# A change to a kernel

A Trainium2 kernel in raw Bass. Each change is traced through the code before it is run; then its result is given, and at the end why.

## The inputs

From the reference program:

~~~python
kernel_name = 'mk_perceiver_d1_seqx_r4_c18f9a'
~~~

The reference program's inputs, by name, type and shape:

~~~text
x: float32 [32, 64, 256]
ctx_1024: float32 [32, 1601, 256]
L0_xattn_W_Q: float32 [256, 256]
L0_xattn_b_Q: float32 [256]
L0_xattn_W_K: float32 [256, 256]
L0_xattn_b_K: float32 [256]
L0_xattn_W_V: float32 [256, 256]
L0_xattn_b_V: float32 [256]
L0_xattn_W_O: float32 [256, 256]
L0_xattn_b_O: float32 [256]
L0_attn_Win: float32 [256, 1024]
L0_attn_bin: float32 [1024]
L0_attn_Wx: float32 [512, 48]
L0_attn_bx: float32 [48]
L0_attn_Wdt: float32 [16, 512]
L0_attn_bdt: float32 [512]
L0_attn_A_log: float32 [512, 16]
L0_attn_Dp: float32 [512]
L0_attn_Wout: float32 [512, 256]
L0_attn_bout: float32 [256]
L0_ffn_router_w: float32 [8, 256]
L0_ffn_router_b: float32 [8]
L0_ffn_w1: float32 [8, 1024, 256]
L0_ffn_b1: float32 [8, 1024]
L0_ffn_w2: float32 [8, 256, 1024]
L0_ffn_b2: float32 [8, 256]
~~~

## The kernel

This version passes the check below. Parts that the changes do not touch are left out, as marked.

~~~python
import concourse.bass as bass
from concourse import mybir
from contextlib import ExitStack
F32 = mybir.dt.float32
F32R = mybir.dt.float32r
ACT = mybir.ActivationFunctionType
ALU = mybir.AluOpType
AX = mybir.AxisListType.X
P = 128
BATCH, LATENTS, DIM = 32, 64, 256
KEYS = 1601
TOK = BATCH * LATENTS
TT = TOK // P
KD = DIM // P
HEADS, HD = 16, 16
HPM = P // HD
GROUPS, HPG = HEADS // 4, 4
# ... lines 18 to 27 left out
BANK = 512
EPS = 1e-5
INNER, STATE, RANK = 512, 16, 16
KI = INNER // P
EXPERTS, FF = 8, 1024
KF = FF // P
TILES = [(s, min(P, KEYS - s)) for s in range(0, KEYS, P)]
CHUNK_TILES = [[0, 1, 2], [3, 4, 5], [6, 7, 8], [9, 10, 11, 12]]
CHUNKS = [(tiles[0] * P, min(KEYS, (tiles[-1] + 1) * P) - tiles[0] * P) for tiles in CHUNK_TILES]
LONGEST = 450
NT = len(TILES)
KEYS_EVEN = KEYS + KEYS % 2
VW = HD + 1
class Names:
    pass
def even(n):
    return n + n % 2
def column_tiles(v):
    return v.rearrange("(m p) -> p m", p=P)
LN_GROUPS = TOK // BANK
GT = TT // LN_GROUPS
def nothing(engine, g):
# ... lines 50 to 56 stand in the diff
        mean_var = ctx.enter_context(nc.sbuf_tensor(f"{tag}_mean_var", [P, TT, 2], F32))
        rstd = ctx.enter_context(nc.sbuf_tensor(f"{tag}_rstd", [P, TT], F32))
        banks = [ctx.enter_context(nc.psum_tensor(f"{tag}_T{i}", [P, BANK], F32)) for i in range(TURNED)]
        stats_ready = ctx.enter_context(nc.semaphore(f"{tag}_stats_ready"))
        var_ready = ctx.enter_context(nc.semaphore(f"{tag}_var_ready"))
# ... lines 62 to 65 left out
        copied = ctx.enter_context(nc.semaphore(f"{tag}_copied"))
        block = ctx.enter_context(nc.Block())
        if sp_start is not None:
            @block.sync
            def _(sp):
                sp_start(sp)
        if pool_start is not None:
            @block.gpsimd
            def _(pool):
                pool_start(pool)
        @block.vector
        def _(dve):
# ... lines 78 to 86 left out
            def normalize(g):
                part = rstd[:, g * GT:(g + 1) * GT]
# ... lines 89 to 91 left out
                for t in range(g * GT, (g + 1) * GT):
                    nc.vector.tensor_scalar(xn[:, t, :], x_tok[:, t, :], mean_var[:, t, 0:1], rstd[:, t:t + 1],
                                            ALU.subtract, ALU.mult).then_inc(normed, 1)
            for g in range(LN_GROUPS):
# ... lines 96 to 101 stand in the diff
                pe.wait_ge(normed, (g + 1) * GT)
                for k in range(KD):
                    n = g * KD + k
                    if n >= TURNED:
                        pe.wait_ge(copied, n + 1 - TURNED)
# ... lines 107 to 123 left out
        def _(act):
# ... lines 125 to 127 left out
            def copy(g):
                for k in range(KD):
                    n = g * KD + k
                    act.wait_ge(transposed, n + 1)
                    if by_steps:
                        first = g * (BANK // LATENTS)
# ... lines 134 to 136 left out
                    else:
                        nc.scalar.copy(xn_T[:, k, g * BANK:(g + 1) * BANK], banks[n % TURNED][:, :]).then_inc(copied, 1)
            for g in range(LN_GROUPS):
                act_before(act, g)
# ... lines 141 to 184 stand in the diff
            pool.wait_ge(mask_made, 1)
            nc.gpsimd.affine_select(out=tile_mask[:, :], in_=tile_mask[:, :], compare_op=ALU.is_ge,
# ... lines 187 to 190 left out
                                    fill=0.0, base=HD - 1, pattern=[[HD, HPM]], channel_multiplier=-1) \
                .then_inc(mask_made, 1)
# ... lines 193 to 232 stand in the diff
def values_unit(*tiles):
    return [("v", tiles)]
def maxima(c, first, last):
# ... lines 236 to 252 left out
UNITS = [unit for tiles, before, after in PAIRS_OF_TILES for unit in sum(before, []) + after]
# ... lines 254 to 260 left out
for tiles, before, after in PAIRS_OF_TILES:
# ... lines 262 to 270 left out
COPIED_KINDS = ("v",)
CREDIT = 2
STORE_CREDIT = 16
def attention(nc, d, s, batches=BATCH):
    with ExitStack() as ctx:
        def sb(name, shape, dt=F32):
            return ctx.enter_context(nc.sbuf_tensor(name, shape, dt))
        def sem(name):
            return ctx.enter_context(nc.semaphore(name))
# ... lines 280 to 293 left out
        probs = [sb(f"probs{i}", [P, HEADS * LATENTS]) for i in range(2)]
        mixed = [sb(f"mixed{i}", [P, 4 * LATENTS]) for i in range(2)]
# ... lines 296 to 302 stand in the diff
        unit_evacuated = sem("unit_evacuated")
        unit_copied = sem("unit_copied")
# ... lines 305 to 314 left out
        block = ctx.enter_context(nc.Block())
        NC = len(CHUNKS)
        def wait_evacuated(engine, b, u):
            copied = UNITS[u][0] in COPIED_KINDS
            of_engine = [i for i in range(NU) if (UNITS[i][0] in COPIED_KINDS) == copied]
            engine.wait_ge(unit_copied if copied else unit_evacuated, b * len(of_engine) + of_engine.index(u) + 1)
# ... lines 321 to 333 stand in the diff
        def _(pool):
            def mask_queries(b, par, tokens):
                if not isinstance(b, int) or b >= 1:
# ... lines 337 to 345 left out
                shape = [P, KD, HPG, LATENTS]
# ... lines 347 to 366 left out
            for b in range(1, batches):
                prepare(b, b % 2, more=b + 1 < batches)
        @block.vector
# ... lines 370 to 376 stand in the diff
                    .then_inc(hi_split, 1)
            def unit(b, par, u):
# ... lines 379 to 399 left out
                else:
                    shape = [P, 4, P]
# ... lines 402 to 572 left out
def attention_memory(nc, ctx):
    def sb(name, shape, dt=F32):
        return ctx.enter_context(nc.sbuf_tensor(name, shape, dt))
    s = Names()
    s.queries, s.head_mask, s.bk = sb("queries", [P, KD, TOK]), sb("head_mask", [P, HPG]), sb("bk", [P, KD])
    s.one = sb("one", [P, 1])
    s.wk_hi, s.wk_lo = sb("wk_hi", [P, KD, DIM], F32R), sb("wk_lo", [P, KD, DIM], F32R)
# ... lines 580 to 585 stand in the diff
        def sb(name, shape, dt=F32):
            return ctx.enter_context(nc.sbuf_tensor(name, shape, dt))
        def sem(name):
            return ctx.enter_context(nc.semaphore(name))
        G = HEADS // 4
# ... lines 591 to 594 left out
        mixed = sb("mixed_b", [P, BATCH, G, LATENTS])
# ... lines 596 to 598 left out
        wo = sb("wo", [P, G, DIM])
        bv = sb("bv", [P, G])
        bo = sb("bo", [P, DIM])
        spread = [ctx.enter_context(nc.psum_tensor(f"o_spread{i}", [P, PAIR, G * LATENTS], F32)) for i in range(SPREAD_RING)]
        outs = [ctx.enter_context(nc.psum_tensor(f"o_outs{i}", [P, BANK], F32)) for i in range(OUTS_RING)]
        loaded, cleared, sums_loaded = sem("o_loaded"), sem("o_cleared"), sem("o_sums_loaded")
        mixed_loaded = [sem(f"mixed_loaded{c}") for c in range(TOK // BANK)]
        row_of_made = sem("row_of_made")
        inverted, spread_done, divided, biased = (
            sem("o_inverted"), sem("o_spread_done"), sem("o_divided"), sem("o_biased"))
        projected, added, bias_added = sem("o_projected"), sem("o_added"), sem("o_bias_added")
        NCH = TOK // BANK
        def sp_start(sp):
            sp.dma_start(inverse[:, :], d.mixed.rearrange("b (j i) n -> b j i n", i=32)[:, :, HD, :]
                         .rearrange("b j n -> (b j) n")).then_inc(sums_loaded, 16)
            for c in range(NCH):
                batches = slice(c * CB, (c + 1) * CB)
                sp.dma_start(mixed[:, batches, :, :].rearrange("p b g l -> p b (g l)"),
                             d.mixed.rearrange("b p n -> p b n")[:, batches, :]).then_inc(mixed_loaded[c], 16)
            load_ssm_weights(sp, d, s)
        def add_values_bias(act, c):
            act.wait_ge(divided, CT * (c + 1))
            for g in range(G):
                part = mixed_T[:, g, c * BANK:(c + 1) * BANK]
                nc.scalar.activation(part, part, ACT.Identity, bias=bv[:, g:g + 1]).then_inc(biased, 1)
        def act_start(act):
            act.dma_start(bo[:, :], d.b_O.rearrange("(a n) -> a n", a=1).to_broadcast([P, DIM])).then_inc(loaded, 16)
            act.wait_ge(cleared, 2)
            for j in range(4):
                rows = slice(32 * j, 32 * j + HD)
                act.dma_start(wo[rows, :, :], d.W_O.rearrange("(g c e) n -> c e g n", c=4, e=HD)[j]) \
                    .then_inc(loaded, 16)
                act.dma_start(bv[rows, :], d.b_V.rearrange("(g c e) -> c e g", c=4, e=HD)[j],
                              allow_slow_non_contiguous=True).then_inc(loaded, 16)
# ... lines 633 to 639 left out
        def pool_start(pool):
            clear_ssm_weights(nc, pool, s)
            nc.gpsimd.memset(wo[:, :, :], 0.0).then_inc(cleared, 1)
            nc.gpsimd.memset(bv[:, :], 0.0).then_inc(cleared, 1)
            nc.gpsimd.memset(row_of[:, :, :], 0.0).then_inc(row_of_made, 1)
            pool.wait_ge(row_of_made, 1)
            nc.gpsimd.affine_select(out=row_of[:, :, :], in_=row_of[:, :, :], compare_op=ALU.not_equal, fill=1.0,
                                    base=0, pattern=[[-1, P], [0, 32]], channel_multiplier=1) \
                .then_inc(row_of_made, 1)
            pool.wait_ge(loaded, 16 * 9)
            nc.gpsimd.tensor_tensor(s.x_tok[:, :, :], s.x_tok[:, :, :],
                                    bo[:, :].rearrange("p (a n) -> p a n", a=1).to_broadcast([P, TT, DIM]), ALU.add) \
                .then_inc(bias_added, 1)
# ... lines 653 to 671 left out
        def pe_before(pe, c):
            if c == 0:
# ... lines 674 to 676 left out
                pe.wait_ge(loaded, 16 * 9)
            if c + 1 < NCH:
                spread_inverses(pe, c + 1)
            project(pe, c)
        def divide(dve, c):
            dve.wait_ge(mixed_loaded[c], 16)
            for t in range(CT * c, CT * (c + 1)):
                dve.wait_ge(spread_done, t + 1)
                nc.vector.tensor_tensor(
                    mixed_T[:, :, t * P:(t + 1) * P].rearrange("p g (b l) -> p b g l", l=LATENTS),
                    mixed[:, PAIR * t:PAIR * (t + 1), :, :],
                    spread[t % SPREAD_RING][:, :, :].rearrange("p b (g l) -> p b g l", l=LATENTS), ALU.mult) \
                    .then_inc(divided, 1)
        def dve_before(dve, c):
            if c == 0:
                dve.wait_ge(sums_loaded, 16)
                nc.vector.reciprocal(inverse[:, :], inverse[:, :]).then_inc(inverted, 1)
                divide(dve, 0)
            if c + 1 < NCH:
                divide(dve, c + 1)
            dve.wait_ge(bias_added, 1)
            for t in range(CT * c, CT * (c + 1)):
                dve.wait_ge(projected, t + 1)
                nc.vector.tensor_tensor(s.x_tok[:, t, :], s.x_tok[:, t, :], outs[t % OUTS_RING][:, 0:DIM], ALU.add) \
                    .then_inc(added, 1)
            dve.wait_ge(added, CT * (c + 1))
# ... lines 703 to 708 left out
    def sb(name, shape):
        return ctx.enter_context(nc.sbuf_tensor(name, shape, F32))
# ... lines 711 to 735 left out
def ssm_projections(nc, d, s, xn_T):
    with ExitStack() as ctx:
        def sb(name, shape, dt=F32):
            return ctx.enter_context(nc.sbuf_tensor(name, shape, dt))
        def sem(name):
            return ctx.enter_context(nc.semaphore(name))
        BANKS, RING, ZRING = 8, 6, 4
# ... lines 743 to 748 left out
        banks = [ctx.enter_context(nc.psum_tensor(f"s_bank{i}", [P, BANK], F32)) for i in range(BANKS)]
# ... lines 750 to 756 left out
        block = ctx.enter_context(nc.Block())
# ... lines 758 to 778 left out
        def _(pool):
            for n in range(TT):
                pool.wait_ge(rounded, n + 1)
                nc.gpsimd.tensor_tensor(lost[n % RING][:, :], s.steps[:, n, 0, :], lost[n % RING][:, :],
                                        ALU.subtract).then_inc(lost_ready, 1)
# ... lines 784 to 899 left out
STEPS = LATENTS
TILE_STEPS = P // BATCH
NQ = P // BATCH
NG = STATE // NQ
def of_steps(d):
    return d.results[0:4 * TOK, :].rearrange("(r a) n -> r (a n)", a=4)
def ssm_scan(nc, d, s):
    with ExitStack() as ctx:
        def sb(name, shape, dt=F32):
# ... lines 909 to 922 stand in the diff
        z = [sb(f"zg{i}", [P, KI, P]) for i in range(2)]
        a_rep = s.a_rep
# ... lines 925 to 939 stand in the diff
        block = ctx.enter_context(nc.Block())
        @block.sync
        def _(sp):
# ... lines 943 to 947 left out
            for t in range(STEPS):
                if t >= LOADS:
                    sp.wait_ge(added, 2 * (t - LOADS) + 2)
                rows = of_steps(d)[t * BATCH:(t + 1) * BATCH, :]
                for q in range(NQ):
                    sp.dma_start(steps_in[t % LOADS][BATCH * q:BATCH * (q + 1), :, :].rearrange("p i n -> p (i n)"),
                                 rows).then_inc(steps_loaded[t % LOADS], 16)
                if t == 0:
# ... lines 956 to 965 stand in the diff
                    sp.dma_start(s.bout[:, :], d.bout.rearrange("(a n) -> a n", a=1).to_broadcast([P, DIM])) \
# ... lines 967 to 984 left out
        def _(pool):
            pool.wait_ge(a_made, NG)
            for t in range(1, STEPS):
                pool.wait_ge(steps_loaded[t % LOADS], 16 * NQ * (t // LOADS + 1))
                for i in range(2):
# ... lines 990 to 998 stand in the diff
            for g in range(NG):
# ... lines 1000 to 1006 stand in the diff
                act.wait_ge(added, 2 * t + i + 1)
                if t >= HS:
                    act.wait_ge(steps_summed, (t - HS) // TILE_STEPS + 1)
                nc.scalar.copy(h[t % HS][:, 2 * i:2 * i + 2, :], state[i][:, :, :]).then_inc(h_copied, 1)
# ... lines 1011 to 1020 left out
        def _(dve):
            for g in range(NG):
# ... lines 1023 to 1048 stand in the diff
                dve.wait_ge(h_copied, 2 * (t - 1) + i + 1)
                nc.vector.tensor_tensor(state[i][:, :, :], decay[u % DS][:, :, :], state[i][:, :, :], ALU.mult) \
                    .then_inc(kept_done, 1)
            def copy_steps(n):
                dve.wait_ge(steps_summed, n + 1)
                if n >= 2:
                    dve.wait_ge(y_summed, n - 1)
                nc.vector.tensor_copy(part[n % 2][:, :], y_steps[n % 2][:, :]).then_inc(steps_copied, 1)
# ... lines 1057 to 1083 stand in the diff
            gate(TT - 2)
            gate(TT - 1)
        @block.tensor
        def _(pe):
# ... lines 1088 to 1093 left out
            def add(t, i):
                if t == 0:
                    pe.wait_ge(a_made, NG)
                else:
# ... lines 1098 to 1107 stand in the diff
            def sum_states(n, g):
                if g == 0:
                    pe.wait_ge(c_diag_done, TILE_STEPS * (n + 1))
# ... lines 1111 to 1113 left out
                for i in range(TILE_STEPS):
                    t = n * TILE_STEPS + i
                    last = nc.tensor.matmul(y_steps[n % 2][BATCH * i:BATCH * (i + 1), :], c_diag[t % CS][:, g, :],
                                            h[t % HS][:, g, :], start=(g == 0), stop=(g == NG - 1),
                                            skip_group_check=True)
# ... lines 1119 to 1131 stand in the diff
            pe.wait_ge(skip_made, KI)
            for t in range(STEPS):
                add(t, 0)
                add(t, 1)
                n, step = divmod(t, TILE_STEPS)
# ... lines 1137 to 1150 left out
def ssm_output(nc, d, s, xn, xn_T, logits_bank):
    with ExitStack() as ctx:
        RING = 3
        banks = [ctx.enter_context(nc.psum_tensor(f"out_bank{i}", [P, BANK], F32)) for i in range(RING)]
        rw = ctx.enter_context(nc.sbuf_tensor("rw", [P, KD, EXPERTS], F32))
        rw_loaded = ctx.enter_context(nc.semaphore("rw_loaded"))
        projected = ctx.enter_context(nc.semaphore("out_projected"))
        added = ctx.enter_context(nc.semaphore("out_added"))
        bias_added = ctx.enter_context(nc.semaphore("out_bias_added"))
        def sp_start(sp):
            sp.dma_start(rw[:, :, :], d.router_w_T.rearrange("(k p) e -> p k e", p=P)).then_inc(rw_loaded, 16)
        def pool_start(pool):
            for t in range(TT):
                nc.gpsimd.tensor_tensor(s.x_tok[:, t, :], s.x_tok[:, t, :], s.bout[:, :], ALU.add) \
                    .then_inc(bias_added, 1)
# ... lines 1166 to 1173 left out
        def pe_after(pe, g):
            pe.wait_ge(rw_loaded, 16)
            for t in range(g * GT, (g + 1) * GT):
                for k in range(KD):
                    nc.tensor.matmul(logits_bank[:, t * EXPERTS:(t + 1) * EXPERTS], xn_T[:, k, t * P:(t + 1) * P],
                                     rw[:, k, :], start=(k == 0), stop=(k == KD - 1))
        def dve_before(dve, g):
            for t in range(g * GT, (g + 1) * GT):
                dve.wait_ge(bias_added, t + 1)
                dve.wait_ge(projected, t + 1)
                nc.vector.tensor_tensor(s.x_tok[:, t, :], s.x_tok[:, t, :], banks[t % RING][:, 0:DIM], ALU.add) \
                    .then_inc(added, 1)
            dve.wait_ge(added, (g + 1) * GT)
# ... lines 1187 to 1190 left out
ST = SLOTS // P
# ... lines 1192 to 1196 left out
        def sb(name, shape, dt=F32):
            return ctx.enter_context(nc.sbuf_tensor(name, shape, dt))
        def sem(name):
            return ctx.enter_context(nc.semaphore(name))
# ... lines 1201 to 1211 left out
        before = sb("before", [P, TT, E, E])
# ... lines 1213 to 1242 left out
        loaded = sem("r_loaded")
# ... lines 1244 to 1247 left out
        step = sem("r_step")
# ... lines 1249 to 1252 left out
        block = ctx.enter_context(nc.Block())
        @block.sync
        def _(sp):
            sp.dma_start(rb[:, :], d.router_b.rearrange("(a e) -> a e", a=1).to_broadcast([P, E])).then_inc(loaded, 16)
            for i in range(2):
                sp.dma_start(d.rows[0:2 * TOK, :].rearrange("(t i p) n -> p t i n", p=P, i=2)[:, :, i, :], xn[:, :, :]) \
                    .then_inc(rows_stored, 16)
            sp.wait_ge(zeros_made, 1)
            sp.dma_start(d.rows[2 * TOK:2 * TOK + P, :], zeros[:, :]).then_inc(rows_stored, 16)
            sp.dma_start(s.b1_all[:, :, :], d.b1_T.rearrange("e p k -> p e k")).then_inc(s.biases_loaded, 16)
            sp.dma_start(s.b2_all[:, :, :], d.b2.rearrange("(a e) n -> a e n", a=1).to_broadcast([P, EXPERTS, DIM])) \
                .then_inc(s.biases_loaded, 16)
            sp.wait_ge(blocks_known, 1)
            load_weights(sp, d, s, 0, 0)
            sp.wait_ge(rows_stored, 48)
# ... lines 1268 to 1307 left out
        def _(act):
            act.wait_ge(shifted, 1)
            nc.scalar.activation(coef[:, :, :], coef[:, :, :], ACT.Exp).then_inc(exped, 1)
# ... lines 1311 to 1407 left out
        def sb(name, shape, dt=F32):
            return ctx.enter_context(nc.sbuf_tensor(name, shape, dt))
        def sem(name):
            return ctx.enter_context(nc.semaphore(name))
# ... lines 1412 to 1419 left out
        rows = [sb(f"rows{i}", [P, ST, DIM]) for i in range(2)]
# ... lines 1421 to 1439 left out
        down_done, y_done = sem("down_done"), sem("y_done2")
        block = ctx.enter_context(nc.Block())
# ... lines 1442 to 1445 left out
        def _(sp):
            def load(j, par, more):
                if isinstance(j, int) and j == 0:
                    return
                at_least(sp, w1_split, j - 1)
                at_least(sp, w2_split, j - 1)
                load_weights(sp, d, s, j, par)
            each_block(sp, load)
# ... lines 1454 to 1596 left out
            turn(0, 0)
            each_block(pe, compute)
def combine(nc, d, s):
    with ExitStack() as ctx:
# ... lines 1601 to 1607 stand in the diff
        def _(sp):
            for g in range(LN_GROUPS):
                sp.dma_start(fetched[g][:, :, :, :].rearrange("p t i n -> p (t i) n"),
                             results[:, 2 * g * GT:2 * (g + 1) * GT, :]) \
                    .then_inc(fetched_sem[g], 16)
            for g in range(LN_GROUPS):
                sp.wait_ge(added, 2 * GT * (g + 1))
# ... lines 1615 to 1622 stand in the diff
                dve.wait_ge(fetched_sem[g], 16)
                for i in range(2):
                    if i > 0:
                        dve.wait_ge(added, 2 * GT * g + GT)
                    for t in range(GT):
                        x = s.x_tok[:, g * GT + t, :]
                        nc.vector.scalar_tensor_tensor(x, fetched[g][:, t, i, :],
                                                       s.weight[:, i, g * GT + t:g * GT + t + 1], x,
                                                       ALU.mult, ALU.add).then_inc(added, 1)
def perceiver(nc, d):
    with ExitStack() as ctx:
# ... lines 1634 to 1651 stand in the diff
        s.block_expert = sb("block_expert", [P, BLOCKS], U32)
        with ExitStack() as inner:
            s.a, s.dp = inner.enter_context(nc.sbuf_tensor("a", [P, KI, STATE], F32)), \
                inner.enter_context(nc.sbuf_tensor("dp", [P, KI], F32))
            ssm_weights(nc, inner, s)
            xn_T = inner.enter_context(nc.sbuf_tensor("xn_T", [P, KD, TOK], F32))
            attention_output(nc, d, s, xn, xn_T)
            s.xs = inner.enter_context(nc.sbuf_tensor("xs", [P, KI, TOK], F32))
# ... lines 1660 to 1696 left out
def build(nc, shapes):
    def array(name):
        return nc.dram_tensor(f"in_{name}", shapes[name], F32, kind="ExternalInput").ap()
    d = Names()
    d.x, d.ctx_T = array("x"), array("ctx_T")
    d.W_Q, d.b_Q, d.W_K, d.b_K = array("W_Q"), array("b_Q"), array("W_K"), array("b_K")
    d.W_V, d.b_V, d.W_O, d.b_O = array("W_V"), array("b_V"), array("W_O"), array("b_O")
# ... lines 1704 to 1708 left out
    d.mixed = nc.dram_tensor("scratch_mixed", (BATCH, P, DIM), F32).ap()
    d.z = nc.dram_tensor("scratch_z", (KI, P, TOK), F32).ap()
    d.bc = nc.dram_tensor("scratch_bc", (2, STATE, TOK), F32).ap()
    d.rows = nc.dram_tensor("scratch_rows", (2 * TOK + P, DIM), F32).ap()
# ... lines 1713 to 1723 left out
~~~

## The check

Each version is built for the chip and then run in the instruction-level simulator with its race detector on. The run must end, and the outputs must be finite and agree with the reference within bounds. A version can fail by a data race, a semaphore race, a deadlock, NaN or inf, wrong values, a read of memory that it has not written, or a refusal by the build. The simulator fills memory that was never written with NaN and refuses most reads of bytes that still belong to an earlier tile.

## Change 1, to the kernel above

~~~diff
--- before.py
+++ after.py
@@ -50,7 +50,7 @@
     pass
 def normalize_and_transpose(nc, tag, x_tok, xn, xn_T, ident, sp_start=None, pool_start=None,
                             pe_before=nothing, act_before=nothing, dve_before=nothing, pe_after=nothing,
-                            by_steps=False):
+                            act_after=nothing, dve_end=None, by_steps=False):
     with ExitStack() as ctx:
         TURNED = 3
         stats = ctx.enter_context(nc.sbuf_tensor(f"{tag}_stats", [P, TT, 6], F32))
@@ -96,6 +96,8 @@
                 dve_before(dve, g)
                 statistics(g)
                 normalize(g)
+            if dve_end is not None:
+                dve_end(dve)
         @block.tensor
         def _(pe):
             def turn(g):
@@ -141,44 +143,52 @@
                 root(g)
                 if g >= 1:
                     copy(g - 1)
+                if g >= 2:
+                    act_after(act, g - 2)
             copy(LN_GROUPS - 1)
+            act_after(act, LN_GROUPS - 2)
+            act_after(act, LN_GROUPS - 1)
 def load_constants(nc, d, s):
     with ExitStack() as ctx:
-        loaded = ctx.enter_context(nc.semaphore("constants_loaded"))
         filled = ctx.enter_context(nc.semaphore("constants_filled"))
         block = ctx.enter_context(nc.Block())
         @block.sync
         def _(sp):
-            sp.dma_start(s.x_tok[:, :, :], d.x.rearrange("(t p) d -> p t d", p=P)).then_inc(loaded, 16)
-            sp.wait_ge(loaded, 16)
+            def load_x(g):
+                tiles = slice(g * GT, (g + 1) * GT)
+                sp.dma_start(s.x_tok[:, tiles, :], d.x.rearrange("(t p) d -> p t d", p=P)[:, tiles, :]) \
+                    .then_inc(s.x_loaded[g], 16)
+            load_x(0)
+            load_x(1)
+            sp.dma_start(s.wq[:, :, :], d.W_Q.rearrange("(k p) n -> p k n", p=P)).then_inc(s.q_loaded, 16)
+            sp.dma_start(s.bq[:, :], column_tiles(d.b_Q), allow_slow_non_contiguous=True).then_inc(s.q_loaded, 16)
+            load_x(2)
+            load_x(3)
+            for dst, src in ((s.wk, d.W_K), (s.wv, d.W_V)):
+                sp.dma_start(dst[:, :, :], src.rearrange("(k p) n -> p k n", p=P)).then_inc(s.kv_loaded, 16)
+            sp.dma_start(s.bk[:, :], column_tiles(d.b_K), allow_slow_non_contiguous=True).then_inc(s.kv_loaded, 16)
+            for c in range(2):
+                load_context(sp, d, s, 0, c)
         @block.gpsimd
         def _(pool):
             nc.gpsimd.memset(s.ident[:, :], 0.0).then_inc(filled, 1)
             pool.wait_ge(filled, 1)
             nc.gpsimd.affine_select(out=s.ident[:, :], in_=s.ident[:, :], compare_op=ALU.not_equal, fill=1.0,
                                     base=0, pattern=[[-1, P]], channel_multiplier=1).then_inc(filled, 1)
-def project_queries(nc, d, s, xn_T):
+def load_context(sp, d, s, b, c):
+    start, size = CHUNKS[c]
+    sp.dma_start(s.ctx_whole[c % 2][:, :, 0:size],
+                 d.ctx_T[bass.ds(b, 1), :, start:start + size]
+                 .rearrange("a (k p) s -> p (a k) s", p=P)).then_inc(s.ctx_loaded[c % 2], 16)
+def normalize_and_project_queries(nc, d, s, xn, xn_T):
     with ExitStack() as ctx:
-        wq = ctx.enter_context(nc.sbuf_tensor("wq", [P, KD, DIM], F32))
-        wk = ctx.enter_context(nc.sbuf_tensor("wk", [P, KD, DIM], F32))
-        wv = ctx.enter_context(nc.sbuf_tensor("wv", [P, KD, DIM], F32))
-        bq = ctx.enter_context(nc.sbuf_tensor("bq", [P, KD], F32))
         tile_mask = ctx.enter_context(nc.sbuf_tensor("tile_mask", [P, HPM], F32))
         banks = [ctx.enter_context(nc.psum_tensor(f"q_bank{i}", [P, BANK], F32)) for i in range(4)]
-        loaded = ctx.enter_context(nc.semaphore("q_loaded"))
         mask_made = ctx.enter_context(nc.semaphore("mask_made"))
         hi_made = ctx.enter_context(nc.semaphore("weights_hi_made"))
         projected = ctx.enter_context(nc.semaphore("q_projected"))
         copied = ctx.enter_context(nc.semaphore("q_copied"))
-        block = ctx.enter_context(nc.Block())
-        @block.sync
-        def _(sp):
-            for dst, src in ((wq, d.W_Q), (wk, d.W_K), (wv, d.W_V)):
-                sp.dma_start(dst[:, :, :], src.rearrange("(k p) n -> p k n", p=P)).then_inc(loaded, 16)
-            sp.dma_start(bq[:, :], column_tiles(d.b_Q), allow_slow_non_contiguous=True).then_inc(loaded, 16)
-            sp.dma_start(s.bk[:, :], column_tiles(d.b_K), allow_slow_non_contiguous=True).then_inc(loaded, 16)
-        @block.gpsimd
-        def _(pool):
+        def pool_start(pool):
             nc.gpsimd.memset(s.one[:, :], 1.0)
             nc.gpsimd.memset(s.ctx_whole[(len(CHUNKS) - 1) % 2][:, :, CHUNKS[-1][1]:LONGEST], 0.0)
             nc.gpsimd.memset(tile_mask[:, :], 1.0).then_inc(mask_made, 1)
@@ -193,40 +203,40 @@
             pool.wait_ge(mask_made, 3)
             nc.gpsimd.tensor_tensor(s.head_mask[:, :], tile_mask[:, 0:HPG], tile_mask[:, HPG:HPM], ALU.add) \
                 .then_inc(mask_made, 1)
-        @block.vector
-        def _(dve):
-            dve.wait_ge(loaded, 80)
-            nc.vector.tensor_copy(s.wk_hi[:, :, :], wk[:, :, :]).then_inc(hi_made, 1)
-            nc.vector.tensor_copy(s.wv_hi[:, :, :], wv[:, :, :]).then_inc(hi_made, 1)
+        def dve_before(dve, g):
+            dve.wait_ge(s.x_loaded[g], 16)
+        def dve_end(dve):
+            dve.wait_ge(s.kv_loaded, 48)
+            nc.vector.tensor_copy(s.wk_hi[:, :, :], s.wk[:, :, :]).then_inc(hi_made, 1)
+            nc.vector.tensor_copy(s.wv_hi[:, :, :], s.wv[:, :, :]).then_inc(hi_made, 1)
             dve.wait_ge(hi_made, 2)
-            for lo, whole, hi in ((s.wk_lo, wk, s.wk_hi), (s.wv_lo, wv, s.wv_hi)):
+            for lo, whole, hi in ((s.wk_lo, s.wk, s.wk_hi), (s.wv_lo, s.wv, s.wv_hi)):
                 nc.vector.tensor_tensor(lo[:, :, :], whole[:, :, :], hi[:, :, :].bitcast(F32), ALU.subtract) \
                     .then_inc(hi_made, 1)
             for v in s.values:
                 nc.vector.memset(v[:, :, :, HD:VW], 1.0)
-        @block.tensor
-        def _(pe):
-            pe.wait_ge(loaded, 80)
-            n = 0
+        def pe_after(pe, c):
+            if c == 0:
+                pe.wait_ge(s.q_loaded, 32)
             for m in range(KD):
-                for c in range(TOK // BANK):
-                    if n >= 4:
-                        pe.wait_ge(copied, n - 3)
-                    for k in range(KD):
-                        last = nc.tensor.matmul(banks[n % 4][:, :], wq[:, k, m * P:(m + 1) * P],
-                                                xn_T[:, k, c * BANK:(c + 1) * BANK],
-                                                start=(k == 0), stop=(k == KD - 1))
-                    last.then_inc(projected, 1)
-                    n += 1
-        @block.scalar
-        def _(act):
-            n = 0
+                n = c * KD + m
+                if n >= 4:
+                    pe.wait_ge(copied, n - 3)
+                for k in range(KD):
+                    last = nc.tensor.matmul(banks[n % 4][:, :], s.wq[:, k, m * P:(m + 1) * P],
+                                            xn_T[:, k, c * BANK:(c + 1) * BANK],
+                                            start=(k == 0), stop=(k == KD - 1))
+                last.then_inc(projected, 1)
+        def act_after(act, c):
+            if c == 0:
+                act.wait_ge(s.q_loaded, 32)
             for m in range(KD):
-                for c in range(TOK // BANK):
-                    act.wait_ge(projected, n + 1)
-                    nc.scalar.activation(s.queries[:, m, c * BANK:(c + 1) * BANK], banks[n % 4][:, :],
-                                         ACT.Identity, bias=bq[:, m:m + 1]).then_inc(copied, 1)
-                    n += 1
+                n = c * KD + m
+                act.wait_ge(projected, n + 1)
+                nc.scalar.activation(s.queries[:, m, c * BANK:(c + 1) * BANK], banks[n % 4][:, :],
+                                     ACT.Identity, bias=s.bq[:, m:m + 1]).then_inc(copied, 1)
+        normalize_and_transpose(nc, "ln1", s.x_tok, xn, xn_T, s.ident, pool_start=pool_start, dve_before=dve_before,
+                                dve_end=dve_end, pe_after=pe_after, act_after=act_after)
 PAIRS = [0, 2, 1, 3, 4, 6, 5, 7]
 def keys_unit(m, c):
     return [("k", m, c)]
@@ -296,7 +306,6 @@
         work = [ctx.enter_context(nc.psum_tensor(f"work{i}", [P, BANK], F32)) for i in range(WORK_BANKS)]
         scores = [ctx.enter_context(nc.psum_tensor(f"scores{i}", [P, KD * BANK], F32)) for i in range(2)]
         acc = ctx.enter_context(nc.psum_tensor("acc", [P, BANK], F32))
-        ctx_loaded = [sem(f"ctx_loaded{i}") for i in range(2)]
         hi_split = sem("hi_split")
         lo_split = sem("lo_split")
         unit_done = sem("unit_done")
@@ -321,13 +330,11 @@
         @block.sync
         def _(sp):
             def load(b):
-                for c, (start, size) in enumerate(CHUNKS):
+                for c in range(NC):
                     g = b * NC + c
-                    if not isinstance(b, int) or g >= 2:
+                    if g >= 2:
                         sp.wait_ge(lo_split, g - 1)
-                    sp.dma_start(s.ctx_whole[c % 2][:, :, 0:size],
-                                 d.ctx_T[bass.ds(b, 1), :, start:start + size]
-                                 .rearrange("a (k p) s -> p (a k) s", p=P)).then_inc(ctx_loaded[c % 2], 16)
+                        load_context(sp, d, s, b, c)
             for b in range(batches):
                 load(b)
         @block.gpsimd
@@ -370,7 +377,7 @@
         def _(dve):
             def split(b, c):
                 n = even(CHUNKS[c][1])
-                dve.wait_ge(ctx_loaded[c % 2], (b * (NC // 2) + c // 2 + 1) * 16)
+                dve.wait_ge(s.ctx_loaded[c % 2], (b * (NC // 2) + c // 2 + 1) * 16)
                 if not isinstance(b, int) or b >= 1:
                     dve.wait_ge(unit_done, (b - 1) * NU + LAST_OF_CHUNK[c] + 1)
                 nc.vector.tensor_copy(ctx_hi[c][:, :, 0:n], s.ctx_whole[c % 2][:, :, 0:n]) \
@@ -580,6 +587,7 @@
     s.wv_hi, s.wv_lo = sb("wv_hi", [P, KD, DIM], F32R), sb("wv_lo", [P, KD, DIM], F32R)
     s.ctx_whole = [sb(f"ctx_whole{i}", [P, KD, LONGEST]) for i in range(2)]
     s.values = [sb(f"values{i}", [P, NT, HEADS, VW]) for i in range(2)]
+    s.ctx_loaded = [ctx.enter_context(nc.semaphore(f"ctx_loaded{i}")) for i in range(2)]
     return s
 def attention_output(nc, d, s, xn, xn_T):
     with ExitStack() as ctx:
@@ -909,14 +917,15 @@
             return ctx.enter_context(nc.sbuf_tensor(name, shape, dt))
         def sem(name):
             return ctx.enter_context(nc.semaphore(name))
+        DVE_FEATURES = 192
+        POOL_FEATURES = INNER - DVE_FEATURES
         LOADS, DS, CS, BS, HS = 6, 4, 12, 3, 8
-        b_of = [sb(f"b_of{i}", [P, NQ, STEPS]) for i in range(2)]
+        b_of = sb("b_of", [P, 2, NQ, STEPS])
         c_of = sb("c_of", [P, NG, STEPS])
-        same_batch = sb("same_batch", [P, BATCH])
         skip = sb("skip", [P, KI, P])
         a_wide = sb("a_wide", [P, NG, INNER])
         steps_in = [sb(f"steps_in{i}", [P, 2, INNER]) for i in range(LOADS)]
-        b_diag = [[sb(f"b_diag{n}_{i}", [P, NQ, BATCH]) for i in range(2)] for n in range(BS)]
+        b_diag = [sb(f"b_diag{i}", [P, 2, NQ, BATCH]) for i in range(BS)]
         c_diag = [sb(f"c_diag{i}", [P, NG, BATCH]) for i in range(CS)]
         decay = [sb(f"decay{i}", [P, 2, INNER]) for i in range(DS)]
         part = [sb(f"y_tokens{i}", [P, INNER]) for i in range(2)]
@@ -925,15 +934,18 @@
         h = s.h + [sb(f"h{i}", [P, NG, INNER])[:, :, :] for i in range(HS - len(s.h))]
         state = [ctx.enter_context(nc.psum_tensor(f"state{i}", [P, 2, INNER], F32)) for i in range(2)]
         y_steps = [ctx.enter_context(nc.psum_tensor(f"y_steps{i}", [P, INNER], F32)) for i in range(2)]
-        y = [ctx.enter_context(nc.psum_tensor(f"y{i}", [P, KI, P], F32)) for i in range(2)]
+        y = ctx.enter_context(nc.psum_tensor("y", [P, KI, P], F32))
+        fixed = ctx.enter_context(nc.psum_tensor("fixed", [P, BANK], F32))
+        same_batch = fixed[:, 2 * DVE_FEATURES:2 * DVE_FEATURES + BATCH]
+        a_rest = fixed[:, 0:2 * DVE_FEATURES].rearrange("p (g n) -> p g n", g=2)
         b_cleared, bc_loaded, wout_loaded = sem("b_cleared"), sem("bc_loaded"), sem("wout_loaded")
         x_stored, x_turned = sem("x_stored"), sem("x_turned")
         steps_loaded = [sem(f"steps_loaded{i}") for i in range(LOADS)]
         z_loaded = [sem(f"z_loaded{i}") for i in range(2)]
         batches_matched, skip_made = sem("batches_matched"), sem("skip_made")
-        a_widened, a_turned, a_made = sem("a_widened"), sem("a_turned"), sem("a_made")
+        a_widened, a_turned, a_made, a_parted = sem("a_widened"), sem("a_turned"), sem("a_made"), sem("a_parted")
         b_diag_done, c_diag_done = sem("b_diag_done"), sem("c_diag_done")
-        arg_done, decay_done = sem("arg_done"), sem("decay_done")
+        pool_arg_done, dve_arg_done, decay_done = sem("pool_arg_done"), sem("dve_arg_done"), sem("decay_done")
         kept_done, added, h_copied = sem("kept_done"), sem("added"), sem("h_copied")
         steps_summed, steps_copied, y_summed, y_done = (
             sem("steps_summed"), sem("steps_copied"), sem("y_summed"), sem("y_done"))
@@ -956,10 +968,10 @@
                     for q in range(NQ):
                         sp.dma_start(c_of[BATCH * q:BATCH * (q + 1), :, :],
                                      d.bc[1].rearrange("(g q) (b t) -> q b g t", q=NQ, b=BATCH)[q]).then_inc(bc_loaded, 16)
-                    sp.wait_ge(b_cleared, 2)
+                    sp.wait_ge(b_cleared, 1)
                     for g in range(NG):
                         first = 2 * BATCH * (g % 2)
-                        sp.dma_start(b_of[g // 2][first:first + BATCH, :, :],
+                        sp.dma_start(b_of[first:first + BATCH, g // 2, :, :],
                                      d.bc[0].rearrange("(g q) (b t) -> g b q t", q=NQ, b=BATCH)[g]).then_inc(bc_loaded, 16)
                 if t == 5:
                     sp.dma_start(s.wout[:, :, :], d.Wout.rearrange("(k p) n -> p k n", p=P)).then_inc(wout_loaded, 16)
@@ -990,9 +1002,10 @@
                     u = 2 * (t - 1) + i
                     if u >= DS:
                         pool.wait_ge(kept_done, u - DS + 1)
-                    nc.gpsimd.tensor_tensor(decay[u % DS][:, :, :],
-                                            steps_in[t % LOADS][:, 0:1, :].to_broadcast([P, 2, INNER]),
-                                            a_rep[:, 2 * i:2 * i + 2, :], ALU.mult).then_inc(arg_done, 1)
+                    n = POOL_FEATURES if i == 1 else INNER
+                    nc.gpsimd.tensor_tensor(decay[u % DS][:, :, 0:n],
+                                            steps_in[t % LOADS][:, 0:1, 0:n].to_broadcast([P, 2, n]),
+                                            a_rep[:, 2 * i:2 * i + 2, 0:n], ALU.mult).then_inc(pool_arg_done, 1)
         @block.scalar
         def _(act):
             act.wait_ge(a_turned, NG)
@@ -1000,7 +1013,9 @@
                 nc.scalar.activation(a_rep[:, g, :], state[g // 2][:, g % 2, :], ACT.Exp).then_inc(a_made, 1)
             def decays(t, i):
                 u = 2 * (t - 1) + i
-                act.wait_ge(arg_done, u + 1)
+                act.wait_ge(pool_arg_done, u + 1)
+                if i == 1:
+                    act.wait_ge(dve_arg_done, t)
                 nc.scalar.activation(decay[u % DS][:, :, :], decay[u % DS][:, :, :], ACT.Exp, scale=-1.0) \
                     .then_inc(decay_done, 1)
             def copy(t, i):
@@ -1023,26 +1038,35 @@
                 nc.vector.tensor_copy(a_wide[:, g, :].rearrange("p (k q b) -> p k q b", k=KI, q=NQ),
                                       s.a[:, :, NQ * g:NQ * (g + 1)].rearrange("p k (q a) -> p k q a", a=1)
                                       .to_broadcast([P, KI, NQ, BATCH])).then_inc(a_widened, 1)
-            nc.vector.tensor_reduce(same_batch[:, :], s.ident[:, :].rearrange("p (q b) -> p b q", q=NQ), AX, ALU.add) \
+            nc.vector.tensor_reduce(same_batch, s.ident[:, :].rearrange("p (q b) -> p b q", q=NQ), AX, ALU.add) \
                 .then_inc(batches_matched, 1)
-            for i in range(2):
-                nc.vector.memset(b_of[i][:, :, :], 0.0).then_inc(b_cleared, 1)
+            nc.vector.memset(b_of[:, :, :, :], 0.0).then_inc(b_cleared, 1)
             for k in range(KI):
                 nc.vector.tensor_scalar(skip[:, k, :], s.ident[:, :], s.dp[:, k:k + 1], None, ALU.mult) \
                     .then_inc(skip_made, 1)
-            def diagonals(ring, of, t, done):
-                shape = [P, NG, BATCH]
-                nc.vector.tensor_tensor(ring[:, :, :], of[:, :, t:t + 1].to_broadcast(shape),
-                                        same_batch[:, :].rearrange("p (a b) -> p a b", a=1).to_broadcast(shape),
-                                        ALU.mult).then_inc(done, 1)
-            def b_diagonals(t, i):
+            def b_diagonals(t):
                 if t >= BS:
-                    dve.wait_ge(added, 2 * (t - BS) + i + 1)
-                diagonals(b_diag[t % BS][i], b_of[i], t, b_diag_done)
+                    dve.wait_ge(added, 2 * (t - BS) + 2)
+                shape = [P, 2 * NQ, BATCH]
+                nc.vector.tensor_tensor(b_diag[t % BS][:, :, :, :].rearrange("p i q b -> p (i q) b"),
+                                        b_of[:, :, :, t:t + 1].rearrange("p i q a -> p (i q) a").to_broadcast(shape),
+                                        same_batch.rearrange("p (a b) -> p a b", a=1).to_broadcast(shape),
+                                        ALU.mult).then_inc(b_diag_done, 1)
             def c_diagonals(t):
                 if t >= CS:
                     dve.wait_ge(steps_summed, (t - CS) // TILE_STEPS + 1)
-                diagonals(c_diag[t % CS], c_of, t, c_diag_done)
+                shape = [P, NG, BATCH]
+                nc.vector.tensor_tensor(c_diag[t % CS][:, :, :], c_of[:, :, t:t + 1].to_broadcast(shape),
+                                        same_batch.rearrange("p (a b) -> p a b", a=1).to_broadcast(shape),
+                                        ALU.mult).then_inc(c_diag_done, 1)
+            def rest_of_argument(t):
+                u = 2 * (t - 1) + 1
+                dve.wait_ge(steps_loaded[t % LOADS], 16 * NQ * (t // LOADS + 1))
+                if u >= DS:
+                    dve.wait_ge(kept_done, u - DS + 1)
+                nc.vector.tensor_tensor(decay[u % DS][:, :, POOL_FEATURES:INNER],
+                                        steps_in[t % LOADS][:, 0:1, POOL_FEATURES:INNER].to_broadcast([P, 2, DVE_FEATURES]),
+                                        a_rest, ALU.mult).then_inc(dve_arg_done, 1)
             def keep(t, i):
                 u = 2 * (t - 1) + i
                 dve.wait_ge(decay_done, u + 1)
@@ -1057,27 +1081,29 @@
             def gate(n):
                 dve.wait_ge(y_summed, n + 1)
                 dve.wait_ge(z_loaded[n % 2], 16 * (n // 2 + 1))
-                nc.vector.tensor_tensor(s.y[:, :, n * P:(n + 1) * P], y[n % 2][:, :, :], z[n % 2][:, :, :], ALU.mult) \
+                nc.vector.tensor_tensor(s.y[:, :, n * P:(n + 1) * P], y[:, :, :], z[n % 2][:, :, :], ALU.mult) \
                     .then_inc(y_done, 1)
             dve.wait_ge(batches_matched, 1)
             dve.wait_ge(bc_loaded, 16 * 2 * NQ)
-            for t in range(2):
-                for i in range(2):
-                    b_diagonals(t, i)
+            nc.vector.tensor_copy(a_rest, a_rep[:, 2:4, POOL_FEATURES:INNER]).then_inc(a_parted, 1)
+            dve.wait_ge(a_parted, 1)
+            b_diagonals(0)
+            b_diagonals(1)
             c_diagonals(0)
+            rest_of_argument(1)
             for t in range(1, STEPS):
+                n, step = divmod(t, TILE_STEPS)
                 keep(t, 0)
                 if t + 1 < STEPS:
-                    b_diagonals(t + 1, 0)
+                    b_diagonals(t + 1)
                 c_diagonals(t)
+                if n >= 3 and step == 1:
+                    gate(n - 3)
                 keep(t, 1)
                 if t + 1 < STEPS:
-                    b_diagonals(t + 1, 1)
-                n, step = divmod(t, TILE_STEPS)
+                    rest_of_argument(t + 1)
                 if n >= 2 and step == 0:
                     copy_steps(n - 2)
-                if n >= 3 and step == 1:
-                    gate(n - 3)
             gate(TT - 3)
             copy_steps(TT - 2)
             copy_steps(TT - 1)
@@ -1098,10 +1124,11 @@
                     pe.wait_ge(kept_done, 2 * (t - 1) + i + 1)
                 if i == 0:
                     pe.wait_ge(steps_loaded[t % LOADS], 16 * NQ * (t // LOADS + 1))
-                pe.wait_ge(b_diag_done, 2 * t + i + 1)
+                if i == 0:
+                    pe.wait_ge(b_diag_done, t + 1)
                 for j in range(2):
                     rows = slice(2 * BATCH * j, 2 * BATCH * (j + 1))
-                    last = nc.tensor.matmul(state[i][:, j, :], b_diag[t % BS][i][rows, :, :].rearrange("p q b -> p (q b)"),
+                    last = nc.tensor.matmul(state[i][:, j, :], b_diag[t % BS][rows, i, :, :].rearrange("p q b -> p (q b)"),
                                             steps_in[t % LOADS][rows, 1, :], start=(t == 0), stop=True,
                                             skip_group_check=True)
                 last.then_inc(added, 1)
@@ -1119,13 +1146,13 @@
                 if g == NG - 1:
                     last.then_inc(steps_summed, 1)
             def turn(n, k):
-                if k == 0 and n >= 2:
-                    pe.wait_ge(y_done, n - 1)
-                nc.tensor.matmul(y[n % 2][:, k, :], skip[:, k, :], s.xs[:, k, n * P:(n + 1) * P],
+                if k == 0 and n >= 1:
+                    pe.wait_ge(y_done, n)
+                nc.tensor.matmul(y[:, k, :], skip[:, k, :], s.xs[:, k, n * P:(n + 1) * P],
                                  start=(k == 0), stop=False, skip_group_check=True)
                 if k == 0:
                     pe.wait_ge(steps_copied, n + 1)
-                last = nc.tensor.matmul(y[n % 2][:, k, :], part[n % 2][:, k * P:(k + 1) * P], s.ident[:, :],
+                last = nc.tensor.matmul(y[:, k, :], part[n % 2][:, k * P:(k + 1) * P], s.ident[:, :],
                                         start=False, stop=True, skip_group_check=True)
                 if k == KI - 1:
                     last.then_inc(y_summed, 1)
@@ -1601,7 +1628,6 @@
         fetched = [ctx.enter_context(nc.sbuf_tensor(f"fetched{g}", [P, GT, 2, DIM], F32)) for g in range(LN_GROUPS)]
         fetched_sem = [ctx.enter_context(nc.semaphore(f"fetched_sem{g}")) for g in range(LN_GROUPS)]
         added = ctx.enter_context(nc.semaphore("c_added"))
-        stored = ctx.enter_context(nc.semaphore("stored"))
         block = ctx.enter_context(nc.Block())
         results = d.results[0:2 * TOK, :].rearrange("(t p) n -> p t n", p=P)
         @block.sync
@@ -1615,8 +1641,8 @@
                 for i in range(TILE_STEPS):
                     sp.dma_start(d.out.rearrange("(b t i) n -> i b t n", b=BATCH, i=TILE_STEPS)[i]
                                  [:, g * GT:(g + 1) * GT, :],
-                                 s.x_tok[BATCH * i:BATCH * (i + 1), g * GT:(g + 1) * GT, :]).then_inc(stored, 16)
-            sp.wait_ge(stored, 16 * TILE_STEPS * LN_GROUPS)
+                                 s.x_tok[BATCH * i:BATCH * (i + 1), g * GT:(g + 1) * GT, :]).then_inc(s.stored, 16)
+            sp.wait_ge(s.stored, 16 * TILE_STEPS * LN_GROUPS)
         @block.vector
         def _(dve):
             for g in range(LN_GROUPS):
@@ -1634,18 +1660,24 @@
         def sb(name, shape, dt=F32):
             return ctx.enter_context(nc.sbuf_tensor(name, shape, dt))
         x_tok, ident = sb("x_tok", [P, TT, DIM]), sb("ident", [P, P])
+        stored = ctx.enter_context(nc.semaphore("stored"))
         with ExitStack() as inner:
             s = attention_memory(nc, inner)
             s.x_tok, s.ident = x_tok, ident
-            load_constants(nc, d, s)
             with ExitStack() as first:
                 xn_T = first.enter_context(nc.sbuf_tensor("xn_T1", [P, KD, TOK], F32))
                 xn = first.enter_context(nc.sbuf_tensor("xn1", [P, TT, DIM], F32))
-                normalize_and_transpose(nc, "ln1", x_tok, xn, xn_T, ident)
-                project_queries(nc, d, s, xn_T)
+                s.wq, s.wk, s.wv = [first.enter_context(nc.sbuf_tensor(name, [P, KD, DIM], F32))
+                                    for name in ("wq", "wk", "wv")]
+                s.bq = first.enter_context(nc.sbuf_tensor("bq", [P, KD], F32))
+                s.x_loaded = [first.enter_context(nc.semaphore(f"x_loaded{g}")) for g in range(LN_GROUPS)]
+                s.q_loaded = first.enter_context(nc.semaphore("q_loaded"))
+                s.kv_loaded = first.enter_context(nc.semaphore("kv_loaded"))
+                load_constants(nc, d, s)
+                normalize_and_project_queries(nc, d, s, xn, xn_T)
             attention(nc, d, s)
         s = Names()
-        s.x_tok, s.ident = x_tok, ident
+        s.x_tok, s.ident, s.stored = x_tok, ident, stored
         xn = sb("xn", [P, TT, DIM])
         s.weight = sb("weight", [P, 2, TT])
         s.row_in, s.row_out = sb("row_in", [P, SLOT_TILES], U32), sb("row_out", [P, SLOT_TILES], U32)
~~~

### Trace

1. Hunks in order.
- `normalize_and_transpose`: new `act_after` and `dve_end` hooks.
- `load_constants`: `x_tok` is loaded in four parts on `s.x_loaded[g]`; `wq`/`bq` on `s.q_loaded`, `wk`/`wv`/`bk` on `s.kv_loaded`, and context chunks 0 and 1 on `s.ctx_loaded`.
- Query projection is merged into ln1, in order n = c*KD + m.
- `attention`: `load` skips g < 2; `ctx_loaded` moves to `attention_memory`.
- `ssm_scan`: `b_of` and `b_diag` are merged; `y` becomes one bank; new bank `fixed` holds `same_batch` and `a_rest`; decay arguments for i=1 are split between Pool and DVE; gates move.
- `combine`: `stored` becomes `s.stored`. `perceiver`: allocations move.

2. ln1 loads. `x_tok` now arrives after the constants block. DVE runs `dve.wait_ge(s.x_loaded[g], 16)` before `statistics(g)`, with one DMA per semaphore. `wq` and `bq` give 32 and both PE and ACT wait for 32. `wk`, `wv` and `bk` give 48, and `dve_end` waits for 48. Each wait is for the full total, so shared counts cannot pass early.

3. Does the early context DMA overlap the Pool memset? Chunks 0 and 1 have size 384 and write columns 0:384. The last chunk has size 1601-1152 = 449, so the memset covers column 449 of `ctx_whole[1]`. The bytes are disjoint. In `load`, g=2 waits `lo_split` 1 and g=3 waits 2. `split(0,0)` waits for 16 and `split(0,2)` for 32, matching one preload plus one load. The second increment is issued only after the first split, so no count mixes.

4. Can the ln1 pipeline block? PSUM has 3 turned banks and 4 `q_bank` banks, 7 of 8. ACT runs `copy(1)` then `act_after(0)` at g=2, and `copy(2)` then `act_after(1)` at g=3, then `copy(3)`, `act_after(2)`, `act_after(3)`. PE at c=2 has n=4,5 and needs `copied` 1 and 2, given by `act_after(0)`. At c=3, n=6,7 needs 3 and 4, given by `act_after(1)`. Both come before ACT needs `turn(3)`, or right after work already issued. The exact PE order is in left-out lines, but either placement near these points proceeds. Bank n%4 is rewritten only after its copy.

5. PSUM of the scan: `state` 2x2 banks, `y_steps` 2, `y` 1, `fixed` 1, total 8. `a_rest` takes columns 0:384 and `same_batch` 384:416 of 512. Only DVE touches `fixed`. The PSUM page allows one tensor input from PSUM for VectorE: the diagonals take `b_of` or `c_of` from SBUF, the argument takes `steps_in` from SBUF, and the gate takes `z` from SBUF. All writes are fp32. These operands are legal.

6. `b_diag`: `b_diagonals(t)` waits `added` 2*(t-3)+2, both halves of step t-3. For t=3 that is 2. PE waits `b_diag_done` t+1 at i=0, and i=1 follows on the same queue. `b_of` has one memset, and SP waits `b_cleared` 1. The view (i q) has strides NQ*STEPS and STEPS, which merge.

7. Who writes `a_rest`, and from what? The new line is `nc.vector.tensor_copy(a_rest, a_rep[:, 2:4, POOL_FEATURES:INNER]).then_inc(a_parted, 1)`. `a_rep[:, g, :]` is written by ACT: `nc.scalar.activation(a_rep[:, g, :], state[g // 2][:, g % 2, :], ACT.Exp).then_inc(a_made, 1)`, for g = 0..3. The read wants g = 2 and 3, so it needs `a_made` at 4.
DVE's queue before that read holds the `a_wide` copies, the reduce, the memset, the `skip` multiplies, then `dve.wait_ge(batches_matched, 1)` and `dve.wait_ge(bc_loaded, 16 * 2 * NQ)`. No DVE wait names `a_made`. The printed waits on it are `pool.wait_ge(a_made, NG)` and the PE one in `add(0, i)`.

8. Is the order given indirectly? `batches_matched` is DVE's own. `bc_loaded` reaches 128 from eight DMAs at t == 0: four into `c_of`, then, after `sp.wait_ge(b_cleared, 1)`, four into `b_of`. `b_cleared` is DVE's own memset. The SP loop waits for `added` only at t >= 6, after these DMAs. So the chain to `bc_loaded` passes through SP and DVE only, and neither depends on ACT's Exp. SP's lines 943-947 are left out; nothing printed puts an `a_made` wait there. `a_made` itself comes through `a_widened`, PE, `a_turned` and four Exps, a separate path.
The following `dve.wait_ge(a_parted, 1)` orders only the copy against its own later readers. Before the change DVE did not read `a_rep`, so it needed no such wait. The ACT write and DVE read of columns 320:512 in rows 2 and 3 are therefore unordered. The architecture page says engines synchronize only through semaphores.

9. Remaining scan places. For t=1, u=1, both Pool and DVE fill `decay[1]`, columns 0:320 and 320:512; ACT waits `pool_arg_done` 2 and `dve_arg_done` 1. At t=3, u=5, DVE waits `kept_done` 2, its own earlier `keep(1,1)`. At t=63, u=125 waits 122. `steps_in` is reloaded after `added(t,1)`, which follows from the decay and so from both argument reads. Whether ACT takes `decays` ahead of `copy` is in left-out lines 1011-1020, and no deadlock can be claimed.

10. Single `y`: `turn(n)` waits `y_done` n, so `turn(1)` needs `gate(0)`. DVE runs `gate(0)` at t=13 (n=3, step 1) after `copy_steps(1)` at t=12. `keep(13,0)` needs only the step 12 copy and decay. In the tail, `gate(13)`, then copies 14 and 15, then `gate(14)` and `gate(15)`: `copy_steps(15)` needs `y_summed` 14, which is turn 13, and turn 14 needs `gate(13)`. The chain moves on. PE's calls to `turn` are in lines left out.

11. `combine`: `s.stored` is set on the second `Names()` and outlives the block; the total 16*4*4 still matches.

12. Weighing. The one fault found is the unordered read of `a_rep` by the `a_rest` copy against ACT's Exp writes. It is missing on every schedule as an ordering, so the race detector should report it. Depending on timing, the bytes may also be unwritten or stale, giving a bad read or wrong values, ranked below. The forecast is a data race.

Verdict before the run: it fails with a data race (chance of passing: 9 in 100).

### Result

The version failed with a data race.

~~~text
RaceCondition: Single-core race (core 0)
WRITE(xn) without proper synchronization with prior op READ(xn) which is DVE instruction #1718, but this WRITE is only synchronized with DVE instructions through #1711.
Prior Instruction I-29805 : DVE TensorCopy wait:S[bc_loaded]>=128 out=[dt.float32@fixed_set:[[512, 128], [1, 384]]] in=[dt.float32@xn_set+1344:[[4096, 128], [512, 2], [1, 192]]]  update:S[a_parted]++1
Current Instruction I-29105 : ACT Activation out=[dt.float32@xn_set+1024:[[4096, 128], [1, 512]]] in=[dt.float32@state1_set:[[1024, 128], [1, 512]], 0, 1, 0] func=ActivationFunctionType.Exp  update:S[a_made]++1
~~~

## Trying a fix

Steps 7 and 8 found it: DVE #1718 is the `a_rest` copy reading `a_rep`, which lies in `xn`; I-29105 is ACT's Exp. DVE must wait for `a_made` at NG just before the copy, its only direct read of `a_rep`.

~~~diff
--- before.py
+++ after.py
@@ -1086,4 +1086,5 @@
             dve.wait_ge(batches_matched, 1)
             dve.wait_ge(bc_loaded, 16 * 2 * NQ)
+            dve.wait_ge(a_made, NG)
             nc.vector.tensor_copy(a_rest, a_rep[:, 2:4, POOL_FEATURES:INNER]).then_inc(a_parted, 1)
             dve.wait_ge(a_parted, 1)
~~~

All four Exps count in `a_made`, so the copy reads finished bytes. They need `a_widened` from earlier DVE instructions and the PE turns, nothing printed that DVE issues after the new wait, so a cycle is unlikely. No semaphore or memory is added. The remaining risk is a hidden second fault, chiefly the single `y` bank: `turn` now waits for the preceding `gate`, while PE's calls to `turn` are left out. Chance of passing: 86 in 100.

The patched version stopped with an error in the simulator.

~~~text
RuntimeError: Attempt to update semaphore #109 y_done2 but uncleared and last updated by constants_filled
~~~

### A second try, on top of the first

The race is gone and a second fault shows. The first cause held. Now `y_done2` receives semaphore #109, last counted by `constants_filled` and never cleared. Likely, released numbers return in release order once unused ones run out: `constants_filled` is the first released, and `y_done2` is the last semaphore printed before `combine`. Change 1 drops `constants_loaded` and adds four `x_loaded`, `kv_loaded`, `a_parted` and one more argument count: six net. The overrun agrees: `y_done2`, four `fetched_sem` and `c_added` make six. A repair can save six allocations without mixing counts. `combine` can reuse `x_loaded` from 16 to 32, saving four; `kv_loaded` can be `stored`, with 48 added to its final wait; `a_parted` can be the second count of `batches_matched`. All increments on reused numbers then follow completed waits, so the split loads stay.

~~~diff
--- before.py
+++ after.py
@@ -944,5 +944,5 @@
         z_loaded = [sem(f"z_loaded{i}") for i in range(2)]
         batches_matched, skip_made = sem("batches_matched"), sem("skip_made")
-        a_widened, a_turned, a_made, a_parted = sem("a_widened"), sem("a_turned"), sem("a_made"), sem("a_parted")
+        a_widened, a_turned, a_made = sem("a_widened"), sem("a_turned"), sem("a_made")
         b_diag_done, c_diag_done = sem("b_diag_done"), sem("c_diag_done")
         pool_arg_done, dve_arg_done, decay_done = sem("pool_arg_done"), sem("dve_arg_done"), sem("decay_done")
@@ -1087,6 +1087,6 @@
             dve.wait_ge(bc_loaded, 16 * 2 * NQ)
             dve.wait_ge(a_made, NG)
-            nc.vector.tensor_copy(a_rest, a_rep[:, 2:4, POOL_FEATURES:INNER]).then_inc(a_parted, 1)
-            dve.wait_ge(a_parted, 1)
+            nc.vector.tensor_copy(a_rest, a_rep[:, 2:4, POOL_FEATURES:INNER]).then_inc(batches_matched, 1)
+            dve.wait_ge(batches_matched, 2)
             b_diagonals(0)
             b_diagonals(1)
@@ -1628,5 +1628,5 @@
     with ExitStack() as ctx:
         fetched = [ctx.enter_context(nc.sbuf_tensor(f"fetched{g}", [P, GT, 2, DIM], F32)) for g in range(LN_GROUPS)]
-        fetched_sem = [ctx.enter_context(nc.semaphore(f"fetched_sem{g}")) for g in range(LN_GROUPS)]
+        fetched_sem = s.x_loaded
         added = ctx.enter_context(nc.semaphore("c_added"))
         block = ctx.enter_context(nc.Block())
@@ -1644,9 +1644,9 @@
                                  [:, g * GT:(g + 1) * GT, :],
                                  s.x_tok[BATCH * i:BATCH * (i + 1), g * GT:(g + 1) * GT, :]).then_inc(s.stored, 16)
-            sp.wait_ge(s.stored, 16 * TILE_STEPS * LN_GROUPS)
+            sp.wait_ge(s.stored, 48 + 16 * TILE_STEPS * LN_GROUPS)
         @block.vector
         def _(dve):
             for g in range(LN_GROUPS):
-                dve.wait_ge(fetched_sem[g], 16)
+                dve.wait_ge(fetched_sem[g], 32)
                 for i in range(2):
                     if i > 0:
@@ -1663,4 +1663,5 @@
         x_tok, ident = sb("x_tok", [P, TT, DIM]), sb("ident", [P, P])
         stored = ctx.enter_context(nc.semaphore("stored"))
+        x_loaded = [ctx.enter_context(nc.semaphore(f"x_loaded{g}")) for g in range(LN_GROUPS)]
         with ExitStack() as inner:
             s = attention_memory(nc, inner)
@@ -1672,12 +1673,11 @@
                                     for name in ("wq", "wk", "wv")]
                 s.bq = first.enter_context(nc.sbuf_tensor("bq", [P, KD], F32))
-                s.x_loaded = [first.enter_context(nc.semaphore(f"x_loaded{g}")) for g in range(LN_GROUPS)]
+                s.x_loaded, s.kv_loaded = x_loaded, stored
                 s.q_loaded = first.enter_context(nc.semaphore("q_loaded"))
-                s.kv_loaded = first.enter_context(nc.semaphore("kv_loaded"))
                 load_constants(nc, d, s)
                 normalize_and_project_queries(nc, d, s, xn, xn_T)
             attention(nc, d, s)
         s = Names()
-        s.x_tok, s.ident, s.stored = x_tok, ident, stored
+        s.x_tok, s.ident, s.stored, s.x_loaded = x_tok, ident, stored, x_loaded
         xn = sb("xn", [P, TT, DIM])
         s.weight = sb("weight", [P, 2, TT])
~~~

Six fewer allocations bring the total back to that of the version that passed, so `y_done2` and `combine` should again get unused numbers. Each reused count starts from a finished one: 16 for each `x_loaded`, 48 for `stored`, 1 for `batches_matched`, and the later waits include it. The risks are that the allocator works otherwise than inferred, or that left-out lines use or clear a held number. The matching six outweighs them. Chance of passing: 83 in 100.

The patched version passed the check.

The pass confirms that the `a_made` wait ends the race and that the second patch removes the refusal of `y_done2`; the patched version was not run on a chip. Together they cure both faults. Release-order reuse and an exactly filled supply remain inferences that also rest on left-out allocations. No hunk of the second patch was run alone, so the need for all six savings is unproven. No part of the change is undone; three groups of counts now share semaphores.

## Why change 1 failed

The rule for the first fault is on the Trainium skill's architecture page: engines run in parallel and synchronize only through semaphores. The previous kernel had no printed DVE read of `a_rep`, and Pool waited for `a_made`. A chip is exposed too. A copy that runs early leaves a wrong `a_rest`, used in every `rest_of_argument` (not run).

The second fault has its own rule. A semaphore number given to a new name still holds its old count until it is cleared, and a `wait_ge` on it can then be met before the event it names. Leaving a `with` block releases the number; the message shows that this alone had not cleared it. The previous kernel had six fewer allocations.

Sharing one semaphore on purpose, among sync DMAs or among one engine's compute instructions as here, is sound when the later increments are issued after the earlier total was waited for and the later waits add that total. The thresholds 32 for `x_loaded`, 48 more for `stored` and 2 for `batches_matched` do so.

The trace in hindsight. The forecast of a data race was right. Steps 7 and 8 decided it, and they hold: they named the `a_rest` copy, the missing `a_made` wait and the separate path to `bc_loaded`. The message shows the DVE read before the ACT write, the early-read case that step 12 left to timing. Step 12 counted one fault; the runs showed a second. Steps 2, 5 and 11 checked semaphore thresholds, PSUM banks and the lifetime of `s.stored`, but no step counted the semaphores that the change adds. Steps 4, 8, 9 and 10 touched left-out lines. The first message confirms step 8's reading, and the pass shows that the orders left open in steps 4, 9 and 10 do not block in the patched version.

To carry over. When a change gives an engine its first read of a buffer that another engine fills, look on the reader's own queue for a wait that cannot pass before the writer's last write is done, whether it names the writer's own count or a later one that depends on it; a wait on DMAs that do not depend on that writer does not order it. Count the semaphores that a change adds over the whole kernel as well, since a released number may come back with its old count.
